# A change to a kernel

A Trainium2 kernel in raw Bass. Each change is traced through the code before it is run; then its result is given, and at the end why.

## The inputs

The reference program's inputs, by name, type and shape:

~~~text
x: float32 [1250, 768]
src: int32 [20000]
dst: int32 [20000]
L0_gnn_W1: float32 [768, 768]
L0_gnn_a_src1: float32 [8, 96]
L0_gnn_a_dst1: float32 [8, 96]
L0_gnn_b1: float32 [768]
L0_gnn_W2: float32 [768, 768]
L0_gnn_a_src2: float32 [1, 768]
L0_gnn_a_dst2: float32 [1, 768]
L0_gnn_b2: float32 [768]
L0_ffn_Wg: float32 [768, 4]
L0_ffn_bg: float32 [4]
L0_ffn_We: float32 [4, 768, 8]
L0_ffn_be: float32 [4, 8]
L0_ffn_W1: float32 [4, 8, 768, 384]
L0_ffn_b1: float32 [4, 8, 384]
L0_ffn_W2: float32 [4, 8, 384, 768]
L0_ffn_b2: float32 [4, 8, 768]
~~~

## The kernel

This version passes the check below. Parts that the changes do not touch are left out, as marked.

~~~python
import concourse.bass as bass
from concourse import mybir
from contextlib import ExitStack
F32 = mybir.dt.float32
F32R = mybir.dt.float32r
BF16 = mybir.dt.bfloat16
I32 = mybir.dt.int32
I16 = mybir.dt.int16
U16 = mybir.dt.uint16
ALU = mybir.AluOpType
ACT = mybir.ActivationFunctionType
AX = mybir.AxisListType
P = 128
N = 1250
NT = -(-N // P)
NP = NT * P
TAIL = N - (NT - 1) * P
D = 768
KD = D // P
HALF = D // 2
EDGES = 20000
EP = -(-EDGES // (2 * P))
# ... lines 23 to 29 left out
TW = D + E
# ... lines 31 to 48 left out
SLOPE = 0.2
LN_EPS = 1e-5
NOT_A_NEIGHBOUR = -1e30
PARTS = ((0, 512), (512, 512), (1024, 256))
# ... lines 53 to 57 left out
def node_features(nc, s, x, w1, edge_src, edge_dst, att1):
    with ExitStack() as ctx:
        def sb(name, shape, dt=F32):
            return ctx.enter_context(nc.sbuf_tensor(name, shape, dt))
        def sem(name):
            return semaphore(nc, s, name)
# ... lines 64 to 88 left out
        span = sb("span", [P, 2, 2 * NT])
# ... lines 90 to 103 left out
        pe_al, al_kept, pe_alc, stored = sem("pe_al"), sem("al_kept"), sem("pe_alc"), sem("stored")
        split_hi = sem("split_hi")
        id_done, stat_done = sem("id_done"), sem("stat_done")
        with nc.Block() as block:
# ... lines 108 to 138 left out
            def _(dve):
                step = [0]
                def then(ins):
                    step[0] += 1
                    ins.then_inc(dve_step, 1)
                    dve.wait_ge(dve_step, step[0])
# ... lines 145 to 224 left out
            def _(act):
# ... lines 226 to 235 left out
                with act.Fori(0, NT // 2) as i:
                    for u in range(2):
                        t = 2 * i + u
                        act.wait_ge(pe_xt, t + 1)
                        nc.scalar.activation(
                            s.x_t[:, bass.ds(t, 1), :, :].rearrange("p o (b k) n -> p (o b) (k n)", b=2),
                            ps_x[:, u, :, 0:HALF], ACT.Copy).then_inc(xt_kept, 1)
                for c, (at, width) in enumerate(PARTS):
                    act.wait_ge(pe_al, c + 1)
                    nc.scalar.activation(al_rows[:, at:at + width], ps_al[0:16, c, 0:width],
                                         ACT.Copy).then_inc(al_kept, 1)
            @block.tensor
            def _(pe):
# ... lines 249 to 260 left out
                nc.tensor.transpose(ps_m[0:1, 0:2 * NT], span_col[:, :],
                                    s.ident[0:2 * NT, 0:2 * NT]).then_inc(pe_edges, 1)
# ... lines 263 to 295 left out
                pe.wait_ge(al_kept, 3)
# ... lines 297 to 300 left out
def transform_and_count(nc, s):
    with ExitStack() as ctx:
        def sb(name, shape, dt=F32):
            return ctx.enter_context(nc.sbuf_tensor(name, shape, dt))
        def sem(name):
            return semaphore(nc, s, name)
# ... lines 307 to 317 left out
        best = sb("best", [P, 2, H1])
        ps_h = ctx.enter_context(nc.psum_tensor("ps_h", [P, 2, 512], F32))
        ps_c = ctx.enter_context(nc.psum_tensor("ps_c", [P, 3, 512], F32))
# ... lines 321 to 323 left out
        onehot_made, onehot_used, rel_made = sem("onehot_made"), sem("onehot_used"), sem("rel_made")
        counted, counts_kept, turned, turned_kept = sem("counted"), sem("counts_kept"), sem("turned"), sem("turned_kept")
        mask_made, maxed, best_kept = sem("mask_made"), sem("maxed"), sem("best_kept")
        mask_out = [sem("mask_out0"), sem("mask_out1")]
        with nc.Block() as block:
            @block.sync
            def _(sp):
                sp.dma_start(al_src[:, :, :].rearrange("p h n -> p (h n)"),
                             s.al_dram.ap()[0:H1, :].rearrange("(o h) n -> o (h n)", o=1)
                             .broadcast_to([P, H1 * NP])).then_inc(al_in, 16)
# ... lines 334 to 342 left out
            def _(pool):
                nc.gpsimd.memset(s.h_ext[:, :, :, C1:C1 + 1], 1.0).then_inc(ones_set, 1)
                with pool.Fori(0, NT // 2) as i:
                    for u in range(2):
                        t = 2 * i + u
                        pool.wait_ge(xhi_made, t + 1)
                        nc.gpsimd.tensor_tensor(
                            xt_lo[:, u, :], s.x_t[:, bass.ds(t, 1), :, :].rearrange("p o k n -> p (o k n)"),
                            xt_hi[:, u, :].bitcast(F32), ALU.subtract).then_inc(xlo_made, 1)
            @block.scalar
            def _(act):
# ... lines 354 to 356 left out
                with act.Fori(0, NT // 2) as i:
                    for u in range(2):
                        t = 2 * i + u
                        act.wait_ge(h_kept, t + 2)
                        nc.scalar.activation(
                            xt_hi[:, u, :], s.x_t[:, bass.ds(t, 1), :, :].rearrange("p o k n -> p (o k n)"),
                            ACT.Copy).then_inc(xhi_made, 1)
# ... lines 364 to 368 left out
                        nc.scalar.activation(counts[:, 1024:NP], ps_c[:, 2, 0:256], ACT.Copy).then_inc(counts_kept, 1)
# ... lines 370 to 380 left out
                        nc.scalar.activation(
                            s.count[:, 8:NT, bass.ds(t * P, P)],
                            ps_t[:, 2, 0:2 * P].rearrange("p (b n) -> p b n", n=P),
                            ACT.Copy).then_inc(turned_kept, 1)
            @block.vector
            def _(dve):
                nc.vector.memset(zeros[:, :], 0.0).then_inc(zeroed, 1)
                dve.sem_inc(mask_made, 1)
                made = dve.alloc_register("made_dve")
# ... lines 390 to 392 left out
                def one_hots(t, u):
                    nc.vector.tensor_scalar(dst_rel[:, u, :], s.dst_f[:, :], s.block_col[:, bass.ds(t, 1)],
                                            None, ALU.subtract).then_inc(rel_made, 1)
                    dve.wait_ge(rel_made, t + 1)
                    first = dve.value_load(s.ranges[0:1, bass.ds(t, 1)], min_val=0, max_val=EP - 1)
                    end = dve.value_load(s.ranges[0:1, bass.ds(t + NT, 1)], min_val=1, max_val=EP)
# ... lines 399 to 409 left out
                def largest(t, i, u, first=False):
                    dve.wait_ge(counts_kept, t + 2)
                    if not first:
                        dve.wait_ge(mask_out[u], 16 * i)
                    nc.vector.tensor_scalar(mask[:, u, :], counts[:, :], 0.0, NOT_A_NEIGHBOUR,
                                            ALU.is_equal, ALU.mult).then_inc(mask_made, 1)
                    dve.wait_ge(al_in, 16)
                    dve.wait_ge(mask_made, t + 2)
                    for h in range(H1):
                        if h >= 2:
                            dve.reg_add(freed, freed, 1)
                            now = dve.snap(freed)
                            dve.wait_ge(al_in, 16)
                            dve.wait_ge(maxed, now)
                        nc.vector.tensor_tensor_reduce(
                            junk[:, h % 2, :], mask[:, u, :], al_src[:, h, :], 1.0,
                            2.0 * NOT_A_NEIGHBOUR, ALU.add, ALU.max, best[:, u, h:h + 1]).then_inc(maxed, 1)
                    dve.reg_add(freed, freed, 2)
                    dve.wait_ge(maxed, (t + 1) * H1)
                    nc.vector.tensor_copy(s.al_max[:, bass.ds(t, 1), :].rearrange("p o h -> p (o h)"),
                                          best[:, u, :]).then_inc(best_kept, 1)
                    dve.wait_ge(best_kept, t + 1)
# ... lines 432 to 445 left out
            def _(pe):
                pe.sem_inc(onehot_used, HOTS)
                pe.wait_ge(zeroed, 1)
                made = pe.alloc_register("made_pe")
                pe.reg_mov(made, 0)
                with pe.Fori(0, NT // 2) as i:
                    for u in range(2):
                        t = 2 * i + u
                        first = pe.value_load(s.ranges[0:1, bass.ds(t, 1)], min_val=0, max_val=EP - 1)
                        end = pe.value_load(s.ranges[0:1, bass.ds(t + NT, 1)], min_val=1, max_val=EP)
# ... lines 456 to 490 left out
def attend_by_head(nc, s, bias1, w2, w2_t, att2):
    with ExitStack() as ctx:
        def sb(name, shape, dt=F32):
            return ctx.enter_context(nc.sbuf_tensor(name, shape, dt))
        def sem(name):
            return ctx.enter_context(nc.semaphore(name))
        RINGX = 4
        HIGH_AL = 2 * 32 + 2
        WIDE_AL = HIGH_AL + 32
        rel = sb("rel", [P, NT, 2, H1])
        top = sb("top", [P, 2, NT, H1])
        bend = sb("bend", [P, NT, H1])
# ... lines 503 to 506 left out
        steep, flat = (row_0[:, 0, :], row_1[:, 0, :]), (row_0[:, 1, :], row_1[:, 1, :])
        late = -(-2 * NP // D)
        score = sb("score", [P, RINGX, NP])
# ... lines 510 to 524 left out
        cols_made, rel_made, rel_turned, rel_kept, rel_out = (sem("cols_made"), sem("rel_made_2"), sem("rel_turned"),
                                                              sem("rel_kept"), sem("rel_out"))
        rows_in = [sem("rows_in0"), sem("rows_in1")]
        head_set, scored, exped, joined, mixed = (sem("head_set"), sem("scored"), sem("exped"), sem("joined"),
# ... lines 529 to 545 left out
        with nc.Block() as block:
            @block.sync
            def _(sp):
# ... lines 549 to 551 left out
                sp.wait_ge(rel_kept, 3)
                sp.dma_start(s.rel_dram.ap(), rel_rows[:, :]).then_inc(rel_out, 16)
                sp.wait_ge(rel_out, 16)
                def load_rows(h, u):
                    sp.dma_start(steep[u], s.rel_dram.ap()[h:h + 1, :].broadcast_to([P, NP])) \
                      .then_inc(rows_in[u], 16)
                    sp.dma_start(flat[u], s.rel_dram.ap()[h + H1:h + H1 + 1, :].broadcast_to([P, NP])) \
                      .then_inc(rows_in[u], 16)
                stored = [0]
                def store_g(h, u):
                    sp.wait_ge(elued, h + 3)
                    now = g_head[:, u, :].rearrange("p (t n) -> p t n", n=P)
                    for k in range(h * C1 // P, (h * C1 + C1 - 1) // P + 1):
                        a, b = max(h * C1, k * P), min(h * C1 + C1, k * P + P)
                        for first, end in (((0, 2), (2, NT)) if h == H1 - 1 else ((0, NT),)):
                            sp.dma_start(s.g[a - k * P:b - k * P, first:end, k, :],
                                         now[a - h * C1:b - h * C1, first:end, :]).then_inc(g_out, 16)
# ... lines 569 to 588 left out
                sp.dma_start(s.count_dram.ap(), s.count[:, :, :]).then_inc(count_out, 16)
                w2_rows = w2.rearrange("(k p) d -> p k d", p=P)
                sp.dma_start(w2_raw[:, late:KD, :], w2_rows[:, late:KD, :]).then_inc(w2_in, 16)
                for h in range(H1):
                    if h < H1 - 2:
                        sp.wait_ge(scored, (h + 1) * NT)
                        load_rows(h + 2, h % 2)
                    elif h == H1 - 2:
                        sp.wait_ge(scored, (H1 - 1) * NT)
# ... lines 598 to 607 left out
            def _(pool):
# ... lines 609 to 611 left out
                def stage_terms(h, u):
                    nc.gpsimd.tensor_copy(wa_now[:, u, :].rearrange("p (c w) -> p c w", w=WIDE_AL)[:, :, 0:2],
                                          wa[:, bass.ds(h, 1), :].broadcast_to([C1, 3, 2])).then_inc(wa_set, 1)
# ... lines 615 to 630 left out
            def _(act):
                act.wait_ge(rel_turned, 1)
                for c, (at, width) in enumerate(PARTS):
                    act.wait_ge(rel_turned, c + 1)
                    nc.scalar.activation(rel_rows[:, at:at + width], ps_r[0:16, 0:width],
                                         ACT.Copy).then_inc(rel_kept, 1)
                act.sem_inc(out_kept, 2)
                act.wait_ge(bias_in, 32)
                def keep_out(h, u):
                    act.wait_ge(mixed, (h + 1) * NT + 2)
                    act.wait_ge(elued, h + 1)
                    nc.scalar.activation(out_t[:, u, 0:1024].rearrange("p (a n) -> p a n", a=2),
                                         ps_o[u][0:C1 + 1, 0:2, :], ACT.Copy)
                    nc.scalar.activation(out_t[:, u, 1024:N], ps_o[u][0:C1 + 1, 2, 0:WID[2]],
                                         ACT.Copy).then_inc(out_kept, 1)
                def exp_out(h, u):
                    act.wait_ge(scaled, h + 3)
                    act.wait_ge(elued, h + 2)
                    nc.scalar.activation(neg_t[:, 0:N], out_t[0:C1, u, 0:N], ACT.Exp,
                                         bias=bias_col[:, bass.ds(h, 1)]).then_inc(neg_exped, 1)
                def head(h, i, u, first=False, last=False):
                    for t in range(NT):
                        slot = (2 * u + t) % RINGX
                        act.wait_ge(scored, h * NT + t + 1)
                        nc.scalar.activation(score[:, slot, 0:N], score[:, slot, 0:N], ACT.Exp,
                                             bias=s.al_col[:, t, bass.ds(h, 1)]).then_inc(exped, 1)
                        if t == 2 and not first:
                            keep_out(h - 1, 1 - u)
                        if t == 4 and first:
                            act.wait_ge(wa_summed, 1)
                            nc.scalar.activation(wa[:, :, :], ps_r[0:C1, 0:2 * H1]
                                                 .rearrange("p (k a) -> p k a", a=2), ACT.Copy).then_inc(wa_kept, 1)
                    if not first:
                        exp_out(h - 1, 1 - u)
                def split_w2(k):
                    nc.scalar.activation(s.w2_hi[:, k, :], w2_raw[:, k, :], ACT.Copy).then_inc(hi_made, 1)
# ... lines 667 to 676 left out
                for c, (at, width) in enumerate(PARTS):
                    nc.scalar.activation(s.rows[0:2, at:at + width], ps_al[32 * c:32 * c + 2, 0:width], ACT.Copy)
            @block.vector
            def _(dve):
                n = [0]
                def then(ins):
                    n[0] += 1
                    ins.then_inc(rel_made, 1)
                    dve.wait_ge(rel_made, n[0])
                src, dst = s.al_col[:, :, 0:H1], s.al_col[:, :, H1:2 * H1]
                then(nc.vector.tensor_tensor(top[:, 0], s.al_max[:, :, :], dst, ALU.add))
                then(nc.vector.scalar_tensor_tensor(top[:, 1], top[:, 0], SLOPE, top[:, 0], ALU.mult, ALU.max))
                then(nc.vector.scalar_tensor_tensor(top[:, 1], s.al_max[:, :, :], 0.5 * NOT_A_NEIGHBOUR, top[:, 1],
                                                    ALU.is_gt, ALU.mult))
                nc.vector.tensor_tensor(rel[:, :, 0, :], dst, top[:, 1], ALU.subtract)
                nc.vector.scalar_tensor_tensor(rel[:, :, 1, :], dst, SLOPE, top[:, 1], ALU.mult, ALU.subtract)
                nc.vector.tensor_scalar(bend[:, :, :], src, SLOPE - 1.0, None, ALU.mult).then_inc(cols_made, 1)
# ... lines 694 to 697 left out
                def make_score(h, t, u):
                    slot = (2 * u + t) % RINGX
                    dve.wait_ge(joined, h * NT + t + 1)
                    nc.vector.scalar_tensor_tensor(score[:, slot, 0:N], flat[u][:, 0:N], bend[:, t, bass.ds(h, 1)],
                                                   steep[u][:, 0:N], ALU.add, ALU.max).then_inc(scored, 1)
# ... lines 703 to 721 left out
                def head(h, i, u, first=False, last=False):
                    for t in range(NT):
                        if t < NT - 2:
                            make_score(h, t + 2, u)
                        elif not last:
                            if t == NT - 2:
                                dve.wait_ge(rows_in[1 - u], 32 * (i + u) + 32)
                            make_score(h + 1, t + 2 - NT, 1 - u)
                        slot = (2 * u + t) % RINGX
                        dve.wait_ge(exped, h * NT + t + 1)
                        dve.wait_ge(mixed, h * NT + t + 1)
                        nc.vector.scalar_tensor_tensor(prob[:, t % 2, 0:N], score[:, slot, 0:N], 1.0,
                                                       s.count[:, t, 0:N], ALU.min,
                                                       ALU.mult).then_inc(joined, 1)
                        if not first:
# ... lines 737 to 742 left out
                def split_w2(k):
                    dve.wait_ge(hi_made, k + 1)
                    nc.vector.tensor_tensor(s.w2_lo[:, k, :], w2_raw[:, k, :],
                                            s.w2_hi[:, k, :].bitcast(F32), ALU.subtract).then_inc(lo_made, 1)
                dve.wait_ge(bias_in, 32)
                dve.wait_ge(rows_in[0], 32)
                for t in range(2):
                    make_score(0, t, 0)
# ... lines 751 to 759 left out
            def _(pe):
# ... lines 761 to 763 left out
                nc.tensor.matmul(ps_al[0:HIGH_AL, :], wa_now[:, 0, 0:HIGH_AL],
                                 wa_now[:, 0, 0:1].broadcast_to([C1, 512]), start=True, stop=False)
                pe.wait_ge(cols_made, 1)
                for c, (at, width) in enumerate(PARTS):
                    if c:
                        pe.wait_ge(rel_kept, c)
                    for t in range(at // P, (at + width) // P):
                        last = nc.tensor.transpose(ps_r[0:16, t * P - at:(t + 1) * P - at],
                                                   rel[:, t, :, :].rearrange("p a h -> p (a h)"), s.ident[:, :])
                    last.then_inc(rel_turned, 1)
                pe.wait_ge(rel_kept, 3)
                pe.wait_ge(bias_in, 32)
                pe.wait_ge(cols_in, 16)
                for k in range(H1):
                    for j in range(KD):
                        last = nc.tensor.matmul(ps_r[0:C1, 2 * k:2 * k + 2], w2_cols[:, j, k * C1:(k + 1) * C1],
                                                att_col[:, j, :], start=(j == 0), stop=(j == KD - 1))
                last.then_inc(wa_summed, 1)
                def head(h, i, u, first=False, last=False):
                    pe.wait_ge(head_set, h + 1)
                    pe.wait_ge(out_kept, h + 1)
                    for t in range(NT):
                        pe.wait_ge(joined, h * NT + t + RINGX + 1)
                        for c in range(3):
                            turn = nc.tensor.matmul(ps_o[u][0:C1 + 1, c, 0:WID[c]], h_head[:, u, t, :],
                                                    prob[:, t % 2, 512 * c:512 * c + WID[c]],
                                                    start=(t == 0), stop=(t == NT - 1))
                        turn.then_inc(mixed, 1)
                    if not first:
                        add_terms(h - 1, 1 - u).then_inc(al_added, 1)
                def add_terms(h, u, last=False):
                    pe.wait_ge(wa_set, h + 1)
                    pe.wait_ge(elued, h + 3)
                    for c, (at, width) in enumerate(PARTS):
                        turn = nc.tensor.matmul(ps_al[0:HIGH_AL, 0:width],
                                                wa_now[:, u, c * HIGH_AL:(c + 1) * HIGH_AL],
                                                g_head[:, u, at:at + width], start=False,
                                                stop=(last and c == 2))
                    return turn
                over_heads(pe, head)
                add_terms(H1 - 1, 1, last=True).then_inc(al_summed, 1)
def second_layer(nc, s):
    with ExitStack() as ctx:
        def sb(name, shape, dt=F32):
# ... lines 808 to 822 stand in the diff
        bend = sb("bend2", [P, NT])
        ps = [ctx.enter_context(nc.psum_tensor(f"ps_h2{u}", [P, 2, 512], F32)) for u in range(2)]
        ps_all = ctx.enter_context(nc.psum_tensor("ps_all", [P, 3, 512], F32))
        ps_c = ctx.enter_context(nc.psum_tensor("ps_cols", [P, 512], F32))
        everywhere = ps_all[:, :, :].rearrange("p a n -> p (a n)")[:, 0:NP]
        mask_in = [sem(f"mask2_in{q}") for q in range(MASKS)]
# ... lines 829 to 876 stand in the diff
                    nc.scalar.activation(s.h2_hi[:, t, 0:D].rearrange("p (b d) -> p b d", b=2),
# ... lines 878 to 904 stand in the diff
                def then(ins):
                    n[0] += 1
                    ins.then_inc(step, 1)
                    dve.wait_ge(step, n[0])
                def largest(t):
                    dve.wait_ge(mask_in[t % MASKS], 16 * (t // MASKS + 1))
                    if t >= 2:
                        dve.wait_ge(maxed, t - 1)
# ... lines 913 to 966 stand in the diff
                last.then_inc(al_turned, 1)
                for c, (at, width) in enumerate(PARTS):
                    last = nc.tensor.matmul(ps_all[:, c, 0:width], s.ident[0:2, 0:1].broadcast_to([2, P]),
# ... lines 970 to 986 stand in the diff
                            for n, (a, b) in enumerate(((hi, s.w2_hi), (hi, s.w2_lo), (lo, s.w2_hi))):
                                last = nc.tensor.matmul(ps[t % 2][:, half, 0:HALF], a, b[:, k, at:at + HALF],
                                                        start=(k == 0 and n == 0),
                                                        stop=(k == KD - 1 and n == 2))
                    last.then_inc(summed, 1)
def mix_and_route(nc, s, x, bias2, wg, we, bg, be):
    with ExitStack() as ctx:
        def sb(name, shape, dt=F32):
            return ctx.enter_context(nc.sbuf_tensor(name, shape, dt))
        def sem(name):
            return ctx.enter_context(nc.semaphore(name))
        p_hi = sb("p_hi", [P, 2, NT, P], F32R)
        p_lo = sb("p_lo", [P, 2, NT, P], F32R)
        x_in_t = sb("x_in_t", [P, 2, D])
        x2 = sb("x2", [P, 2, D])
        xf = sb("xf", [P, 2, D])
        xf_t = sb("xf_t", [P, 2, KD, P])
        b_row = sb("b_row", [P, D])
        wr = sb("wr", [P, KD, RC])
        br = sb("br", [P, RC])
        zi = sb("zi", [P, 2, 2])
        stats = sb("stats2", [P, 2, 2, 6])
        mv = sb("mv2", [P, 2, 2])
        veps = sb("veps2", [P, 2, 1])
        half_neg = sb("half_neg", [P, 1])
        ahead = sb("ahead", [P, G, EG, EG], BF16)
        tied = sb("tied", [P, G, EG, EG], BF16)
        before = sb("before", [P, EG, EG], BF16)
        rstd = sb("rstd2", [P, 2, 1])
        ps_o = [ctx.enter_context(nc.psum_tensor(f"ps_mix{u}", [P, 2, 512], F32)) for u in range(2)]
        ps_x = ctx.enter_context(nc.psum_tensor("ps_xf", [P, 2, 512], F32))
# ... lines 1018 to 1029 left out
        with nc.Block() as block:
            @block.sync
            def _(sp):
                sp.dma_start(b_row[:, :], bias2.broadcast_to([P, D])).then_inc(br_in, 16)
                sp.dma_start(br[:, 0:G], bg.broadcast_to([P, G])).then_inc(br_in, 16)
                sp.dma_start(br[:, G:RC], be.broadcast_to([P, E])).then_inc(br_in, 16)
# ... lines 1036 to 1058 left out
            def _(pool):
# ... lines 1060 to 1062 left out
                nc.gpsimd.affine_select(out=before[:, :, :], in_=before[:, :, :], compare_op=ALU.is_gt, fill=0.0,
# ... lines 1064 to 1076 left out
            def _(act):
                def split(t, u):
                    nc.scalar.activation(p_hi[:, u], s.prob2[:, :, bass.ds(t * P, P)], ACT.Copy).then_inc(phi_made, 1)
                split(0, 0)
                split(1, 1)
                with act.Fori(0, NT // 2) as i:
                    for u in range(2):
                        t = 2 * i + u
                        act.wait_ge(mixed, t + 1)
                        nc.scalar.activation(p_hi[:, u], s.prob2[:, :, bass.ds((t + 2) % NT * P, P)],
                                             ACT.Copy).then_inc(phi_made, 1)
                        act.wait_ge(turned, t + 1)
                        nc.scalar.activation(xf_t[:, u].rearrange("p (b k) n -> p b (k n)", b=2),
                                             ps_x[:, :, 0:HALF], ACT.Copy).then_inc(xft_kept, 1)
            @block.vector
            def _(dve):
                def split(u):
                    nc.vector.tensor_tensor(p_lo[:, u], s.prob2[:, :, bass.ds(low_at[0], P)],
                                            p_hi[:, u].bitcast(F32), ALU.subtract).then_inc(plo_made, 1)
# ... lines 1096 to 1102 left out
                def then(ins):
                    ins.then_inc(stat, 1)
                    dve.reg_add(steps, steps, 1)
                    done = dve.snap(steps)
                    dve.wait_ge(br_in, 48)
                    dve.wait_ge(stat, done)
                def rank_experts(t):
                    el = s.el[:, bass.ds(t, 1), :].rearrange("p o (g e) -> p (o g) e", g=G)
                    wide = [P, G, EG, EG]
                    rival, own = el.unsqueeze(2).broadcast_to(wide), el.unsqueeze(3).broadcast_to(wide)
                    nc.vector.tensor_tensor(ahead[:, :, :, :], rival, own, ALU.is_gt)
                    then(nc.vector.tensor_tensor(tied[:, :, :, :], rival, own, ALU.is_equal))
                    then(nc.vector.tensor_tensor(tied[:, :, :, :], tied[:, :, :, :],
                                                 before[:, :, :].unsqueeze(1).broadcast_to(wide), ALU.mult))
# ... lines 1117 to 1121 left out
                def normalize(t, i, u, first=False):
# ... lines 1123 to 1127 left out
                    if not first:
# ... lines 1129 to 1141 left out
                    if not first:
                        dve.wait_ge(xf_out[u], 16 * i)
                    nc.vector.tensor_scalar(xf[:, u, :], x2[:, u, :], mv[:, u, 0:1], rstd[:, u, :],
                                            ALU.subtract, ALU.mult).then_inc(xf_made, 1)
# ... lines 1146 to 1156 left out
                normalize(0, 0, 0, first=True)
                normalize(1, 0, 1, first=True)
# ... lines 1159 to 1165 left out
            def _(pe):
                def mix(t, u, half, first=False):
                    if not first:
                        pe.wait_ge(x2_made, t - 1)
                    at = half * W2H
                    for k in range(NT):
                        hi, lo = p_hi[:, u, k, :], p_lo[:, u, k, :]
                        for n, (a, b) in enumerate(((hi, s.h2_hi), (hi, s.h2_lo), (lo, s.h2_hi))):
                            last = nc.tensor.matmul(ps_o[u][:, half, 0:W2H], a, b[:, k, at:at + W2H],
                                                    start=(k == 0 and n == 0),
                                                    stop=(k == NT - 1 and n == 2))
                    if half == 1:
                        last.then_inc(mixed, 1)
                def turn(t, u, first=False):
                    pe.wait_ge(xf_made, t + 1)
                    if not first:
# ... lines 1182 to 1196 left out
                def step(t, u, first=False, second=False):
# ... lines 1198 to 1219 left out
        last = nc.tensor.matmul(ps[:, 0:2 * NT], s.one_row[:, t, :],
                                s.token_now[:, t, :], start=(t == 0), stop=(t == NT - 1))
# ... lines 1222 to 1230 left out
def plan_experts(nc, s, w1, b1, w2, b2):
    with ExitStack() as ctx:
        def sb(name, shape, dt=F32):
            return ctx.enter_context(nc.sbuf_tensor(name, shape, dt))
        def sem(name):
            return ctx.enter_context(nc.semaphore(name))
        before_b = sb("g_before_b", [P, G, G], BF16)
        before = sb("g_before", [P, G, G])
# ... lines 1239 to 1277 left out
        consts, step, shifted, exped = sem("g_consts"), sem("g_step"), sem("g_shifted"), sem("g_exped")
# ... lines 1279 to 1282 left out
        with nc.Block() as block:
# ... lines 1284 to 1320 left out
            def _(act):
                act.wait_ge(shifted, 1)
                nc.scalar.activation(weight[:, :, :], weight[:, :, :], ACT.Exp)
                nc.scalar.activation(g_weight[:, :, :], g_weight[:, :, :], ACT.Exp).then_inc(exped, 1)
                for c, (at, width) in enumerate(PARTS):
                    act.wait_ge(turned, c + 1)
                    nc.scalar.activation(s.gates_hi[:, at:at + width], ps_t[0:E, c, 0:width],
                                         ACT.Copy).then_inc(kept, 1)
                act.wait_ge(b2_in, 16)
                nc.scalar.activation(s.b2_hi[:, :], b2_all[:, :], ACT.Copy).then_inc(kept, 1)
            @block.vector
            def _(dve):
                n = [0]
                def then(ins):
                    n[0] += 1
                    ins.then_inc(step, 1)
                    dve.wait_ge(step, n[0])
# ... lines 1338 to 1348 left out
                nc.vector.tensor_tensor(g_weight[:, :, :], gl, g_peak[:, :].unsqueeze(2).broadcast_to([P, NT, G]),
                                        ALU.subtract).then_inc(shifted, 1)
# ... lines 1351 to 1374 left out
                dve.wait_ge(exped, 1)
# ... lines 1376 to 1463 left out
def load_bias(eng, s, b1, e):
    eng.dma_start(s.b1_all[:, bass.ds(e % BRING, 1), :].rearrange("p o m -> p (o m)"),
                  b1[bass.ds(e, 1), :].broadcast_to([P, HID])).then_inc(s.b1_in, 16)
def load_first(eng, s, w1, e, piece):
    at = piece * PIECE
# ... lines 1469 to 1472 left out
    at = piece * PIECE
    eng.dma_start(s.raw2[:, bass.ds(e % WRING, 1), at:at + PIECE].rearrange("p o m -> p (o m)"),
                  w2[bass.ds(e * HID + piece * P, P), :]).then_inc(s.w2_in[piece], 16)
def run_experts(nc, s, w1, b1, w2):
    with ExitStack() as ctx:
        def sb(name, shape, dt=F32):
            return ctx.enter_context(nc.sbuf_tensor(name, shape, dt))
        def sem(name):
            return ctx.enter_context(nc.semaphore(name))
# ... lines 1482 to 1484 left out
        rows = sb("rows", [P, TW])
# ... lines 1486 to 1510 left out
        def over_tiles(eng, name, tile, alone=None):
            count = eng.alloc_register(name)
# ... lines 1513 to 1537 left out
        with nc.Block() as block:
            @block.sync
            def _(sp):
                def load(e, freed=None):
# ... lines 1542 to 1548 left out
                    for arrived, made, begin, w in ((w1_in, w1_lo_made, load_first, w1),
                                                    (w2_in, w2_lo_made, load_second, w2)):
                        for piece in range(3):
                            if freed is not None:
# ... lines 1553 to 1555 left out
                                sp.wait_ge(made, split)
# ... lines 1557 to 1571 left out
            def _(pool):
# ... lines 1573 to 1617 left out
                count = pool.alloc_register("pool_tiles")
# ... lines 1619 to 1655 left out
                to, made, rest = pool.snap(two_on), pool.snap(one_on), pool.snap(landed)
# ... lines 1657 to 1667 left out
            def _(act):
# ... lines 1669 to 1672 left out
                def weights(e, which):
                    raw, hi, arrived, made = ((raw1, w1_hi, w1_in, w1_hi_made), (raw2, w2_hi, w2_in, w2_hi_made))[which]
# ... lines 1675 to 1713 left out
            def _(dve):
# ... lines 1715 to 1720 left out
                def weights(e, part, pieces):
                    raw, hi, lo, halved, made = ((raw1, w1_hi, w1_lo, w1_hi_made, w1_lo_made),
# ... lines 1723 to 1836 left out
def finish(nc, s, out):
    with ExitStack() as ctx:
        def sb(name, shape, dt=F32):
            return ctx.enter_context(nc.sbuf_tensor(name, shape, dt))
        def sem(name):
            return ctx.enter_context(nc.semaphore(name))
# ... lines 1843 to 1848 left out
        with nc.Block() as block:
# ... lines 1850 to 1872 left out
            def _(dve):
                for t in range(NT):
                    dve.wait_ge(biased, t + 1)
                    dve.wait_ge(sums_in[t], 16)
                    rows = total[:, t, :].rearrange("p (b d) -> p b d", b=2)
                    nc.vector.tensor_tensor(rows, ps[t % 2][:, :, 0:HALF], rows, ALU.add).then_inc(added, 1)
def program(nc, x, edge_src, edge_dst, w1, att1, bias1, w2, w2_t, att2, bias2, wg, we, bg, be, ew1, eb1, ew2, eb2, out):
    s = Shared()
    s.early = []
    with ExitStack() as ctx:
        def sb(name, shape, dt=F32, where=ctx, side="left"):
            return where.enter_context(nc.sbuf_tensor(name, shape, dt, side=side))
        s.al_dram = nc.dram_tensor("al_dram", [2 * H1, NP], F32)
        s.mask_dram = nc.dram_tensor("mask_dram", [NT, P, NP], BF16)
        s.rel_dram = nc.dram_tensor("rel_dram", [2 * H1, NP], F32)
        s.z_dram = nc.dram_tensor("z_dram", [H1, N], F32)
        s.zi_dram = nc.dram_tensor("zi_dram", [H1, N], F32)
        s.count_dram = nc.dram_tensor("count_dram", [P, NT, NP], U16)
        s.sum_dram = nc.dram_tensor("sum_dram", [ROWS, D], F32)
        s.table = nc.dram_tensor("table", [ROWS, TW], F32)
        s.ident = sb("ident", [P, P])
        s.column = sb("column", [P, NP], I16)
        s.al_col = sb("al_col", [P, NT, 2 * H1])
        s.al2_col = sb("al2_col", [P, NT, 2])
# ... lines 1897 to 1908 left out
                s.count = sb("count", [P, NT, NP], U16, where=layer1, side="right")
# ... lines 1910 to 1913 left out
            s.prob2 = sb("prob2", [P, NT, NP], where=held)
# ... lines 1915 to 1926 left out
            s.h2_hi = sb("h2_hi", [P, NT, D + 4], F32R, where=layer2, side="right")
# ... lines 1928 to 1932 left out
        with ExitStack() as routing:
# ... lines 1934 to 1950 left out
            s.w1_in = [routing.enter_context(nc.semaphore(f"e_w1_in{piece}")) for piece in range(3)]
            s.w2_in = [routing.enter_context(nc.semaphore(f"e_w2_in{piece}")) for piece in range(3)]
# ... lines 1953 to 1999 left out
~~~

## The check

Each version is built for the chip and then run in the instruction-level simulator with its race detector on. The run must end, and the outputs must be finite and agree with the reference within bounds. A version can fail by a data race, a semaphore race, a deadlock, NaN or inf, wrong values, a read of memory that it has not written, or a refusal by the build. The simulator fills memory that was never written with NaN and refuses most reads of bytes that still belong to an earlier tile.

## Change 1, to the kernel above

~~~diff
--- before.py
+++ after.py
@@ -808,15 +808,24 @@
             return ctx.enter_context(nc.sbuf_tensor(name, shape, dt))
         def sem(name):
             return ctx.enter_context(nc.semaphore(name))
-        MASKS, COUNTS, EARLY = 6, 3, 3
+        MASKS, COUNTS, SCORES = 6, 3, 3
+        SPLIT = 4
+        EDGE = SPLIT * P
+        WIDE = NP - EDGE
+        SPANS = ((0, EDGE), (EDGE, WIDE))
+        UNITS = ([(0, t) for t in range(7)] + [(1, t) for t in range(4)]
+                 + [(0, 7), (1, 4), (1, 5), (1, 6), (0, 8), (1, 7), (0, 9), (1, 8), (1, 9)])
+        TURNS = {0: 2, 4: 3, 8: 4, 11: 5, 14: 6, 17: 7, 19: 8}
         g_hi = sb("g_hi", [P, 2, KD, P], F32R)
         g_lo = sb("g_lo", [P, 2, KD, P], F32R)
         work = sb("work", [P, 4 * NP])
         mask = work[:, 0:MASKS * NP // 2].bitcast(BF16).rearrange("p (r n) -> p r n", r=MASKS)
         junk = work[:, 3 * NP:4 * NP].bitcast(BF16).rearrange("p (r n) -> p r n", r=2)
-        steep, flat = work[:, 0:NP], work[:, NP:2 * NP]
-        score = work[:, 2 * NP:4 * NP].rearrange("p (r n) -> p r n", r=2)
-        count = sb("count2", [P, COUNTS, NP], U16)
+        near = sb("rows_near", [P, 2, EDGE])
+        far = work[:, 0:2 * WIDE].rearrange("p (r n) -> p r n", r=2)
+        steep, flat = (near[:, 0, :], far[:, 0, :]), (near[:, 1, :], far[:, 1, :])
+        score = work[:, 2 * NP:2 * NP + SCORES * WIDE].rearrange("p (r n) -> p r n", r=SCORES)
+        count = sb("count2", [P, COUNTS, WIDE], U16)
         best = sb("best2", [P, NT])
         top = sb("top2", [P, 2, NT])
         rel = sb("rel2", [P, NT, 2])
@@ -829,48 +838,56 @@
         count_in = [sem(f"count2_in{q}") for q in range(COUNTS)]
         al_turned, al_kept, al_spread, ones_set = (sem("al2_turned"), sem("al2_kept"), sem("al2_spread"),
                                                    sem("ones2_set"))
-        maxed, step, rel_turned, rel_kept, rel_out, rows_in = (sem("max2"), sem("e_step"), sem("rel2_turned"),
-                                                               sem("rel2_kept"), sem("rel2_out"), sem("rows2_in"))
+        maxed, step, rel_made, rel_turned, rel_kept = (sem("max2"), sem("e_step"), sem("rel2_made"),
+                                                       sem("rel2_turned"), sem("rel2_kept"))
+        rel_out, rows_in = sem("rel2_out"), [sem("rows2_in0"), sem("rows2_in1")]
         ghi_made, glo_made, summed, h_hi, h_lo = (sem("ghi_made"), sem("glo_made"), sem("h2_summed"),
                                                   sem("h2_hi_made"), sem("h2_lo_made"))
         scored, exped, made = sem("scored2"), sem("exped2"), sem("made2")
-        chain = 5
         with nc.Block() as block:
             @block.sync
             def _(sp):
+                def load_count(n):
+                    span, t = UNITS[n]
+                    at, width = SPANS[span]
+                    sp.dma_start(count[:, n % COUNTS, 0:width], s.count_dram.ap()[:, t, at:at + width]) \
+                      .then_inc(count_in[n % COUNTS], 16)
+                def spread_rows(span):
+                    at, width = SPANS[span]
+                    sp.wait_ge(rel_kept, (1, 3)[span])
+                    sp.dma_start(s.rel_dram.ap()[0:2, at:at + width], s.rows[0:2, at:at + width]).then_inc(rel_out, 16)
+                    sp.wait_ge(rel_out, 16 * span + 16)
+                    if span:
+                        sp.wait_ge(maxed, NT)
+                    sp.dma_start(steep[span], s.rel_dram.ap()[0:1, at:at + width].broadcast_to([P, width])) \
+                      .then_inc(rows_in[span], 16)
+                    sp.dma_start(flat[span], s.rel_dram.ap()[1:2, at:at + width].broadcast_to([P, width])) \
+                      .then_inc(rows_in[span], 16)
                 for t in range(MASKS):
                     sp.dma_start(mask[:, t, :], s.mask_dram.ap()[t]).then_inc(mask_in[t], 16)
-                for t in range(COUNTS):
-                    sp.dma_start(count[:, t, :], s.count_dram.ap()[:, t, :]).then_inc(count_in[t], 16)
+                for n in range(COUNTS):
+                    load_count(n)
                 for t in range(MASKS, NT):
                     sp.wait_ge(maxed, t - MASKS + 1)
                     sp.dma_start(mask[:, t - MASKS, :], s.mask_dram.ap()[t]).then_inc(mask_in[t - MASKS], 16)
-                sp.wait_ge(rel_kept, 3)
-                sp.dma_start(s.rel_dram.ap()[0:2, :], s.rows[0:2, :]).then_inc(rel_out, 16)
-                sp.wait_ge(rel_out, 16)
-                sp.wait_ge(maxed, NT)
-                sp.dma_start(steep, s.rel_dram.ap()[0:1, :].broadcast_to([P, NP])).then_inc(rows_in, 16)
-                sp.dma_start(flat, s.rel_dram.ap()[1:2, :].broadcast_to([P, NP])).then_inc(rows_in, 16)
-                for t in range(COUNTS, NT):
-                    sp.wait_ge(made, t - COUNTS + 1)
-                    sp.dma_start(count[:, t % COUNTS, :], s.count_dram.ap()[:, t, :]) \
-                      .then_inc(count_in[t % COUNTS], 16)
+                spread_rows(0)
+                spread_rows(1)
+                for n in range(COUNTS, 2 * NT):
+                    sp.wait_ge(made, n - COUNTS + 1)
+                    load_count(n)
             @block.gpsimd
             def _(pool):
                 nc.gpsimd.memset(s.h2_hi[:, :, D:D + 4].bitcast(F32), 0.0).then_inc(ones_set, 1)
                 nc.gpsimd.memset(s.h2_lo[:, :, D:D + 4].bitcast(F32), 0.0)
                 pool.wait_ge(ones_set, 1)
                 nc.gpsimd.memset(s.h2_hi[:, :, D:D + 1].bitcast(F32), 1.0).then_inc(ones_set, 1)
-                for t in range(NT):
-                    pool.wait_ge(ghi_made, t + 1)
-                    nc.gpsimd.tensor_tensor(g_lo[:, t % 2], s.g[:, t], g_hi[:, t % 2].bitcast(F32),
-                                            ALU.subtract).then_inc(glo_made, 1)
                 pool.wait_ge(ones_set, 2)
             @block.scalar
             def _(act):
                 def split_g(t):
                     if t >= 2:
                         act.wait_ge(summed, t - 1)
+                        act.wait_ge(glo_made, t - 1)
                     nc.scalar.activation(g_hi[:, t % 2], s.g[:, t], ACT.Copy).then_inc(ghi_made, 1)
                 def keep_h(t):
                     act.wait_ge(summed, t + 1)
@@ -878,27 +895,30 @@
                                          ps[t % 2][:, :, 0:HALF], ACT.Copy).then_inc(h_hi, 1)
                     if t + 2 < NT:
                         split_g(t + 2)
-                def exp(t):
-                    act.wait_ge(scored, t + 1)
-                    nc.scalar.activation(score[:, t % 2, :], score[:, t % 2, :], ACT.Exp,
-                                         bias=s.al2_col[:, t, 0:1]).then_inc(exped, 1)
+                def exp(n):
+                    span, t = UNITS[n]
+                    now = score[:, n % SCORES, 0:SPANS[span][1]]
+                    act.wait_ge(scored, n + 1)
+                    nc.scalar.activation(now, now, ACT.Exp, bias=s.al2_col[:, t, 0:1]).then_inc(exped, 1)
                 split_g(0)
                 act.wait_ge(al_turned, 1)
                 nc.scalar.activation(s.al2_col[:, :, :], ps_c[:, 0:2 * NT].rearrange("p (t a) -> p t a", a=2),
                                      ACT.Copy).then_inc(al_kept, 1)
                 split_g(1)
-                for t in range(EARLY):
-                    keep_h(t)
-                for c, (at, width) in enumerate(PARTS):
-                    act.wait_ge(rel_turned, c + 1)
+                keep_h(0)
+                act.wait_ge(rel_turned, 1)
+                nc.scalar.activation(s.rows[0:2, 0:EDGE], ps_c[0:2, 0:EDGE], ACT.Copy).then_inc(rel_kept, 1)
+                keep_h(1)
+                keep_h(2)
+                for c, (at, width) in enumerate(PARTS[1:]):
+                    act.wait_ge(rel_turned, c + 2)
                     nc.scalar.activation(s.rows[0:2, at:at + width], ps_all[0:2, c, 0:width],
                                          ACT.Copy).then_inc(rel_kept, 1)
-                for t in range(EARLY - 1):
-                    exp(t)
-                for t in range(EARLY, NT):
-                    exp(t - 1)
-                    keep_h(t)
-                exp(NT - 1)
+                for n in range(2 * NT):
+                    exp(n)
+                    if n - 1 in TURNS and n > 1:
+                        keep_h(TURNS[n - 1])
+                keep_h(NT - 1)
             @block.vector
             def _(dve):
                 n = [0]
@@ -913,54 +933,82 @@
                     nc.vector.tensor_tensor_reduce(junk[:, t % 2, :], mask[:, t % MASKS, :], everywhere, 1.0,
                                                    2.0 * NOT_A_NEIGHBOUR, ALU.add, ALU.max,
                                                    best[:, t:t + 1]).then_inc(maxed, 1)
+                def relate(first, end):
+                    dve.wait_ge(maxed, end)
+                    src, dst, now = s.al2_col[:, first:end, 0], s.al2_col[:, first:end, 1], slice(first, end)
+                    then(nc.vector.tensor_tensor(top[:, 0, now], best[:, now], dst, ALU.add))
+                    then(nc.vector.scalar_tensor_tensor(top[:, 1, now], top[:, 0, now], SLOPE, top[:, 0, now],
+                                                        ALU.mult, ALU.max))
+                    then(nc.vector.scalar_tensor_tensor(top[:, 1, now], best[:, now], 0.5 * NOT_A_NEIGHBOUR,
+                                                        top[:, 1, now], ALU.is_gt, ALU.mult))
+                    nc.vector.tensor_tensor(rel[:, now, 0], dst, top[:, 1, now], ALU.subtract)
+                    nc.vector.scalar_tensor_tensor(rel[:, now, 1], dst, SLOPE, top[:, 1, now], ALU.mult,
+                                                   ALU.subtract).then_inc(rel_made, 1)
+                    then(nc.vector.tensor_scalar(bend[:, now], src, SLOPE - 1.0, None, ALU.mult))
+                def rest_g(t):
+                    dve.wait_ge(ghi_made, t + 1)
+                    nc.vector.tensor_tensor(g_lo[:, t % 2], s.g[:, t], g_hi[:, t % 2].bitcast(F32),
+                                            ALU.subtract).then_inc(glo_made, 1)
                 def rest_h(t):
                     dve.wait_ge(h_hi, t + 1)
                     nc.vector.tensor_tensor(s.h2_lo[:, t, 0:D].rearrange("p (b d) -> p b d", b=2),
                                             ps[t % 2][:, :, 0:HALF],
                                             s.h2_hi[:, t, 0:D].bitcast(F32).rearrange("p (b d) -> p b d", b=2),
                                             ALU.subtract).then_inc(h_lo, 1)
-                def make_score(t):
-                    if t >= 2:
-                        dve.wait_ge(made, t - 1)
-                    nc.vector.scalar_tensor_tensor(score[:, t % 2, :], flat, bend[:, t:t + 1], steep,
-                                                   ALU.add, ALU.max).then_inc(scored, 1)
-                def make_prob(t):
-                    dve.wait_ge(exped, t + 1)
-                    dve.wait_ge(count_in[t % COUNTS], 16 * (t // COUNTS + 1))
-                    if t >= NT - KD:
-                        dve.wait_ge(glo_made, -(-NP * (t + 1 - NT + KD) // D))
-                    nc.vector.scalar_tensor_tensor(s.prob2[:, t, :], score[:, t % 2, :], 1.0,
-                                                   count[:, t % COUNTS, :], ALU.min, ALU.mult).then_inc(made, 1)
+                def turn_over(t):
+                    rest_h(t)
+                    if t + 2 < NT:
+                        rest_g(t + 2)
+                def make_score(n):
+                    span, t = UNITS[n]
+                    if n >= SCORES:
+                        dve.wait_ge(made, n - SCORES + 1)
+                    dve.wait_ge(rows_in[span], 32)
+                    nc.vector.scalar_tensor_tensor(score[:, n % SCORES, 0:SPANS[span][1]], flat[span], bend[:, t:t + 1],
+                                                   steep[span], ALU.add, ALU.max).then_inc(scored, 1)
+                def make_prob(n):
+                    span, t = UNITS[n]
+                    at, width = SPANS[span]
+                    dve.wait_ge(exped, n + 1)
+                    dve.wait_ge(count_in[n % COUNTS], 16 * (n // COUNTS + 1))
+                    used = NP * t + at + width - NP * (NT - KD)
+                    if used > 0:
+                        dve.wait_ge(glo_made, -(-used // D))
+                    nc.vector.scalar_tensor_tensor(s.prob2[:, t, at:at + width], score[:, n % SCORES, 0:width], 1.0,
+                                                   count[:, n % COUNTS, 0:width], ALU.min, ALU.mult).then_inc(made, 1)
+                rest_g(0)
+                rest_g(1)
                 dve.wait_ge(al_spread, 1)
-                for t in range(4):
+                for t in range(SPLIT):
                     largest(t)
-                rest_h(0)
-                for t in range(4, 8):
+                dve.wait_ge(al_kept, 1)
+                relate(0, SPLIT)
+                for t in range(SPLIT, SPLIT + 2):
                     largest(t)
-                rest_h(1)
-                for t in range(8, NT):
+                turn_over(0)
+                for t in range(SPLIT + 2, SPLIT + 4):
                     largest(t)
-                dve.wait_ge(maxed, NT)
-                dve.wait_ge(al_kept, 1)
-                src, dst = s.al2_col[:, :, 0], s.al2_col[:, :, 1]
-                then(nc.vector.tensor_tensor(top[:, 0], best[:, :], dst, ALU.add))
-                then(nc.vector.scalar_tensor_tensor(top[:, 1], top[:, 0], SLOPE, top[:, 0], ALU.mult, ALU.max))
-                then(nc.vector.scalar_tensor_tensor(top[:, 1], best[:, :], 0.5 * NOT_A_NEIGHBOUR, top[:, 1],
-                                                    ALU.is_gt, ALU.mult))
-                then(nc.vector.tensor_tensor(rel[:, :, 0], dst, top[:, 1], ALU.subtract))
-                then(nc.vector.scalar_tensor_tensor(rel[:, :, 1], dst, SLOPE, top[:, 1], ALU.mult, ALU.subtract))
-                then(nc.vector.tensor_scalar(bend[:, :], src, SLOPE - 1.0, None, ALU.mult))
-                rest_h(EARLY - 1)
-                dve.wait_ge(rows_in, 32)
-                make_score(0)
-                for t in range(NT):
-                    if t + 1 < NT:
-                        make_score(t + 1)
-                    make_prob(t)
-                    if 1 <= t <= NT - EARLY:
-                        rest_h(EARLY - 1 + t)
+                turn_over(1)
+                for t in range(SPLIT + 4, NT):
+                    largest(t)
+                relate(SPLIT, NT)
+                turn_over(2)
+                for m in range(2):
+                    make_score(m)
+                for m in range(2 * NT):
+                    if m and m in TURNS:
+                        turn_over(TURNS[m])
+                    if m + 2 < 2 * NT:
+                        make_score(m + 2)
+                    make_prob(m)
+                rest_h(NT - 1)
             @block.tensor
             def _(pe):
+                def turn_rows(first, end, to):
+                    for b in range(first, end):
+                        last = nc.tensor.transpose(to[0:2, (b - first) * P:(b - first + 1) * P], rel[:, b, :],
+                                                   s.ident[:, :])
+                    last.then_inc(rel_turned, 1)
                 for t in range(NT):
                     last = nc.tensor.transpose(ps_c[:, 2 * t:2 * t + 2], s.rows[0:2, t * P:(t + 1) * P],
                                                s.ident[0:2, 0:2])
@@ -970,17 +1018,19 @@
                                             s.rows[0:2, at:at + width], start=True, stop=True)
                 last.then_inc(al_spread, 1)
                 for t in range(NT):
-                    if t == EARLY:
-                        pe.wait_ge(step, chain)
-                        for c, (at, width) in enumerate(PARTS):
-                            for b in range(at // P, (at + width) // P):
-                                last = nc.tensor.transpose(ps_all[0:2, c, b * P - at:(b + 1) * P - at], rel[:, b, :],
-                                                           s.ident[:, :])
-                            last.then_inc(rel_turned, 1)
+                    if t == 1:
+                        pe.wait_ge(al_kept, 1)
+                        pe.wait_ge(rel_made, 1)
+                        turn_rows(0, SPLIT, ps_c)
                     pe.wait_ge(glo_made, t + 1)
                     if t >= 2:
                         pe.wait_ge(h_lo, t - 1)
                     for half in range(2):
+                        if t == 3 and half:
+                            pe.wait_ge(maxed, NT)
+                            pe.wait_ge(rel_made, 2)
+                            turn_rows(SPLIT, 2 * SPLIT, ps_all[:, 0, :])
+                            turn_rows(2 * SPLIT, NT, ps_all[:, 1, :])
                         at = half * HALF
                         for k in range(KD):
                             hi, lo = g_hi[:, t % 2, k, :], g_lo[:, t % 2, k, :]
~~~

### Trace

1. The diff, hunk by hunk.
 - Constants: `EARLY` goes. `SCORES`, `SPLIT`, `SPANS`, `UNITS` and `TURNS` come. `near` is a new SBUF buffer, `far` and a three-slot `score` lie in `work`, and `count2` narrows to WIDE.
 - Semaphores: `rel_made` is new, `rows_in` becomes a pair, `chain` goes.
 - SP: counts load per unit, and rows spread per span through `rel_dram`.
 - Pool: loses the `g_lo` subtraction. ACT: `split_g` gains a `glo_made` wait, `exp` goes per unit, and the order of `keep_h` calls changes.
 - DVE: `relate`, `rest_g`, `turn_over`, and scores and probs per unit.
 - PE: `turn_rows` writes `ps_c` at t=1 and `ps_all` banks 0 and 1 inside t=3.

2. Numbers. NT=10, NP=1280, EDGE=512, WIDE=768. `UNITS` has 7+4+9=20 entries. Span 0 has t=0..6,7,8,9 and span 1 has t=0..3,4,5,6,7,8,9, so each pair appears once. The units are complete.

3. Overlays in `work` (5120 words). `far` is words 0..1535. `score` is 2560..2560+2304-1=4863. Masks occupy 0..3839 and `junk` 3840..5119. Could a score overwrite a mask still being read? `make_score(0)` follows `relate(SPLIT, NT)`, whose first line is `dve.wait_ge(maxed, end)` with end=10. The DMA into `far` follows `sp.wait_ge(maxed, NT)`. Both close. Space: `near` adds 4096 bytes and `count2` gives back 3·512·2=3072, a growth of 1024 bytes.

4. Is `s.rows` rewritten while PE still reads it? The ACT write of columns 0:512 waits `rel_turned` 1. That comes from PE transposes issued after the spread matmuls, and matmuls complete in program order. `ps_c` is reused after `pe.wait_ge(al_kept, 1)`, so ACT has already read it. At t=3, `ps_all` is rewritten after `maxed` reaches 10, and half 0's group has stopped, in another bank. ACT reads `PARTS[1:]` with c=0,1, which matches `ps_all` banks 0 and 1 at widths 512 and 256. Ordered.

5. Is `rel` complete at `rel_made`? Its first column's op carries no increment, but the next DVE op does. The Trainium skill's page on PSUM calls the VectorE queue strict FIFO, while its VectorE page warns that a same-engine read-after-write needs a semaphore. Here the reader is PE. `attend_by_head` has the same pair before `cols_made`, but that alone proves nothing. The signalling op starts behind the earlier, equally small op and drains after it, so this is a weak suspicion. The chained reads of `top` each pass through `then`, which waits.

6. SP. `spread_rows(0)` waits `rel_kept` 1, writes DRAM, waits `rel_out` 16, then fills `near`. `spread_rows(1)` waits 3, then 32. `load_count(3)` needs `made` 1, and unit 0 needs only `rows_in[0]` and `count_in[0]` 16. Slot 0's next value, 32, is awaited at n=3. No cycle.

7. `g_hi`/`g_lo` now. `split_g(2)` waits `summed` 1 and `glo_made` 1. `rest_g(2)` is in `turn_over(0)`, after `rest_h(0)` has seen `h_hi` 1. PE's earlier use of `g_lo[0]` is over, since `keep_h(0)` waited `summed` 1 before `split_g(2)`. `prob2` over `s.g`: n=6 is (0,6), used=3072, wait 4, with 6 made after m=4. n=17 is (0,9), used=6912, wait 9, and `turn_over(7)` at m=17 has made 10. Closed.

8. Pairing ACT's `keep_h` with DVE's `turn_over`. Outside the loop, ACT runs `keep_h(0)`, `(1)`, `(2)` and DVE runs `turn_over(0)`, `(1)`, `(2)`. In the DVE loop, m=4,8,11,14,17,19 give turns 3,4,5,6,7,8. In the ACT loop, `if n - 1 in TURNS and n > 1` gives n=5→3, 9→4, 12→5, 15→6, 18→7. Does n=5 come in time for m=4? `exp(5)` needs `make_score(5)`, issued at m=3, so yes. At m=17, `exp(18)` needs `make_score(18)` from m=16, also fine.

9. What about key 19? It needs n=20, but `for n in range(2 * NT)` ends at 19, where n-1=18 is not a key. The line after the loop is `keep_h(NT - 1)`, which is tile 9. So `keep_h(8)` is never emitted. Its `split_g` would be index 10, so no split is lost, but one `h_hi` increment and the write of `s.h2_hi[:, 8, 0:D]` are.

10. Following that to the end. `keep_h(7)` brings `h_hi` to 8 and issues `split_g(9)`. DVE's `turn_over(7)` brings `h_lo` to 8 and `glo_made` to 10. PE tile 9 needs `glo_made` 10 and `h_lo` 8, so it runs and `summed` becomes 10. ACT, after `exp(19)`, runs `keep_h(9)`, writes `h2_hi[:, 9]` and makes `h_hi` 9.

11. DVE at m=19 is in `rest_h(8)`: `dve.wait_ge(h_hi, t + 1)` wants 9. Tile 9's increment meets it. DVE then reads `s.h2_hi[:, 8, 0:D].bitcast(F32)`. Is anything there? Pool's memsets cover only D:D+4, and the only ACT writer is `keep_h`. Those bytes were never written under `h2_hi`. They are fresh NaN fill or bytes of an earlier tensor, as `h2_hi` is a `layer2` right-side tensor where `s.count` stood as `layer1`. The exact addresses are in left-out lines.

12. After that read, `make_prob(19)` runs, then `rest_h(NT - 1)` waits `h_hi` 10. Only nine increments exist, so DVE would wait for ever. This is certain too, but later on the same queue than the read in step 11.

13. Weighing. Steps 3 to 7 close, apart from the weak question in step 5. The missing `keep_h(8)` is certain on every schedule. Its first effect is the DVE read of unwritten `h2_hi[:, 8]`, and the second is the hang at `h_hi` 10. If the simulator lets the read through, a hang is what will be seen. Since it refuses reads of an earlier tile's bytes, the read is expected to stop the run first.

Verdict before the run: it reads memory that it has not written, or goes out of bounds (chance of passing: 2 in 100).

### Result

The version read memory that it had not written, or went out of bounds.

~~~text
RuntimeError: Attempt to read data for sbuf tensor h2_hi (id: 78) accessed memory that's potentially conflicting with
  - count (line 1934, 
~~~

## Trying a fix

Step 9 found it: `keep_h(8)` is never emitted. Step 11's read in `rest_h(8)` likely is the message's refused read of `h2_hi`, over bytes still owned by `count`; the text is cut after line 1934. ACT needs both final calls, in tile order after `exp(19)`.

~~~diff
--- before.py
+++ after.py
@@ -919,4 +919,5 @@
                     if n - 1 in TURNS and n > 1:
                         keep_h(TURNS[n - 1])
+                keep_h(NT - 2)
                 keep_h(NT - 1)
             @block.vector
~~~

`keep_h(8)` waits for `summed` 9, which needs only `h_lo` 7 and `glo_made` 9, both available before m=19. It writes tile 8 and brings `h_hi` to 9; `keep_h(9)` then brings it to 10, so both final `rest_h` waits end. No space or split is added. The remaining risk is a race or wrong value behind the early stop, such as the unsignalled `rel` write, whose pattern already passes in `attend_by_head`. Chance of passing: 90 in 100.

The patched version passed the check.

The pass confirms that issuing `keep_h(8)` before `keep_h(9)` ends both the read and the hang; the patched version was not run on a chip. It cures the fault and gives up no part of the change. Moving the key 19 of `TURNS` to 18 should also serve, untested. The likeness that the forecast draws to `attend_by_head` is of an unsignalled `rel` write behind a later signal, not of the same lines: there both `rel` writes are unsignalled and `bend` signals `cols_made`.

## Why change 1 failed

A count matches a producer to its consumer only if every tile's producer is issued, in the order in which the tiles are awaited; `h_hi` does not say which tile raised it. That comes from the code, and the rule that refuses the read comes from the check's statement. Before the change, `for t in range(EARLY, NT)` called `keep_h` for each tile from 3 to 9.

By the code a chip would be harmed (not run): tile 8's `h2_lo` would come from stale bytes, and `rest_h(9)` would wait for ever.

The trace in hindsight. The verdict before the run was right. Step 9 decided it, and steps 10 and 11 carried it correctly to the read. Step 5's "has the same pair before `cols_made`" holds for the two `rel` writes but not for the signal: there a third op, `bend`, signals, whereas here the second `rel` write signals `rel_made`. Step 6 is false in "unit 0 needs only": it also needs `exped` 1, and ACT issues `exp(0)` only after its wait for `rel_turned` 3; its finding of no cycle stands. Its claim that the signalling op "drains after it" remains partly a guess about the chip; the patched version keeps that code, and its pass does not settle what a chip does there. Step 11 left the address to unprinted lines; the message settles that `count` is the earlier tensor. The second fault, step 12's hang, is absent from the patched version, which issues all ten `keep_h` calls.

To carry over. When one engine walks a shared schedule table with an offset such as `n - 1`, check that its loop reaches the table's last key plus the offset, or that lines after the loop issue what the loop leaves out. A bare counter can let a later tile's increment meet the skipped tile's wait.
